# A change to a kernel

A Trainium2 kernel in raw Bass. Each change is traced through the code before it is run; then its result is given, and at the end why.

## The inputs

From the reference program:

~~~python
kernel_name = 'mk_perceiver_d2_seqx_r4_8c0ce6'
~~~

The reference program's inputs, by name, type and shape:

~~~text
x: float32 [2, 256, 256]
ctx_1024: float32 [2, 4096, 256]
mask_1x1xSxS2_ik1: int32 [1, 1, 256, 4096]
L0_xattn_wq: float32 [256, 256]
L0_xattn_wk: float32 [256, 256]
L0_xattn_wv: float32 [256, 256]
L0_xattn_wo: float32 [256, 256]
L0_xattn_rel_bias: float32 [32, 16]
L0_attn_W_in: float32 [256, 1024]
L0_attn_conv_w: float32 [512, 1, 4]
L0_attn_conv_b: float32 [512]
L0_attn_W_x: float32 [512, 33]
L0_attn_A_log: float32 [512, 16]
L0_attn_D_param: float32 [512]
L0_attn_W_out: float32 [512, 256]
L0_ffn_W_r: float32 [256, 256]
L0_ffn_W_k: float32 [256, 256]
L0_ffn_W_v: float32 [256, 256]
L0_ffn_mu_r: float32 [256]
L0_ffn_mu_k: float32 [256]
L1_xattn_Wq: float32 [256, 256]
L1_xattn_bq: float32 [256]
L1_xattn_Wk: float32 [256, 256]
L1_xattn_bk: float32 [256]
L1_xattn_Wv: float32 [256, 256]
L1_xattn_bv: float32 [256]
L1_xattn_Wo: float32 [256, 256]
L1_xattn_bo: float32 [256]
L1_attn_time_decay: float32 [256]
L1_attn_time_first: float32 [256]
L1_attn_key_w: float32 [256, 256]
L1_attn_value_w: float32 [256, 256]
L1_attn_recep_w: float32 [256, 256]
L1_attn_out_w: float32 [256, 256]
L1_ffn_w_gate: float32 [1024, 256]
L1_ffn_w_up: float32 [1024, 256]
L1_ffn_w_down: float32 [256, 1024]
~~~

## The kernel

This version passes the check below. Parts that the changes do not touch are left out, as marked.

~~~python
from contextlib import ExitStack
import numpy as np
import concourse.bass as bass
from concourse import mybir
F32 = mybir.dt.float32
BF16 = mybir.dt.bfloat16
I32 = mybir.dt.int32
ALU = mybir.AluOpType
ACT = mybir.ActivationFunctionType
AX = mybir.AxisListType
B, T, D = 2, 256, 256
S = 4096
H, DH = 16, 16
R = B * T
RT = R // 128
# ... lines 16 to 22 left out
VW = DH + 1
ROWS = 6 * DH
# ... lines 25 to 48 left out
def units_at(L, k, j, part):
    first = total(L, OWN if j >= OWN else 0, j) + sum(UNITS_AT[L][j][:part])
    first, k = (first, k + 2) if j >= OWN else (first + LEAD[L], k + 1)
    return [(k, first + m) for m in range(UNITS_AT[L][j][part] if k < STEPS else 0)]
# ... lines 53 to 61 left out
def build(nc, A, out):
    ctx = ExitStack()
    with ctx:
# ... lines 65 to 67 left out
        def sem(name):
            if name not in sems:
                sems[name] = ctx.enter_context(nc.semaphore(name))
            return sems[name]
        k_dram = [nc.dram_tensor(f"k_parts{L}", (H, 3 * DH, B * S), BF16, kind="Internal").ap() for L in range(2)]
        v_dram = [nc.dram_tensor(f"v_ones{L}", (NG, 128, B * NT * HG * VW), F32, kind="Internal").ap() for L in range(2)]
        q_dram = [nc.dram_tensor(f"q_parts{L}", (3, H * DH, R), BF16, kind="Internal").ap() for L in range(2)]
# ... lines 75 to 77 left out
        xnT = sb("xnT", [128, KC, R], F32)
# ... lines 79 to 85 left out
        stats = sb("stats", [128, RT, 6], F32)
        mv = sb("mv", [128, RT, 2], F32)
        vare = sb("vare", [128, RT], F32)
        nhalf = sb("nhalf", [128, RT], F32)
        rstd = sb("rstd", [128, RT], F32)
        mx = sb("mx", [128, 8, 8], F32)
        mneg = sb("mneg", [128, 8], F32)
        mres = sb("mres", [128, 8], F32)
        mparts = sb("mparts", [128, 3, 8], BF16)
        zr = sb("zr", [128, 64], F32)
        cols = sb("cols", [128, 64], F32)
        fsc = sb("fsc", [128, 48], F32)
        acoef = sb("acoef", [128, DC * NS], F32)
        Kz = [sb(f"Kz{b}", [128, HG, S], BF16) for b in range(B)]
        Tz = sb("Tz", [128, H * 3 * CH], BF16)
        Vz = sb("Vz", [128, B, NT * HG * VW], F32)
        Qz = sb("Qz", [128, H * R], BF16)
        Pz = sb("Pz", [128, 8960], F32)
        OT = sb("OT", [128, NG, R], F32)
        PS = ctx.enter_context(nc.psum_tensor("PS", [128, 8, 512], F32))
        K0, K1 = (Kz[b][:, :, :].rearrange("p h s -> p (h s)").bitcast(F32) for b in range(B))
        Vf = Vz[:, :, :].rearrange("p a b -> p (a b)")
        Qf = Qz[:, :].bitcast(F32)
        OTf = OT[:, :, :].rearrange("p g r -> p (g r)")
        junk = Pz[:, 8192:8960].bitcast(BF16).rearrange("p (a n) -> p a n", a=3)
        def probs(i):
            return Pz[:, 1024 * (i % 4):1024 * (i % 4) + 1024]
        def ctxb(s):
            return Pz[:, 1024 * s:1024 * s + 1024].rearrange("p (k s) -> p k s", k=KC)
        def kb(s, half, part):
            o = 2048 + 1536 * s + 256 * (3 * half + part)
            return Pz[:, o:o + 256].bitcast(BF16)
        def kres(half):
            return Pz[:, 5120 + 512 * half:5632 + 512 * half]
        def vb(s):
            return Pz[:, 6144 + 1088 * s:6144 + 1088 * s + 1088].rearrange("p (g w) -> p g w", g=NG)
        def tile3(zone, o, c, n):
            return zone[:, o:o + c * n].rearrange("p (c n) -> p c n", c=c)
        wk = [tile3(Vf, 0, KC, D), tile3(K0, 0, KC, D)]
        wv = [tile3(Vf, 512, KC, D), tile3(K0, 512, KC, D)]
        wq = [tile3(Vf, 1024, KC, D), tile3(Pz, 1536, KC, D)]
        win = tile3(K0, 1536, KC, 2 * DI)
        wx = tile3(K0, 3584, DC, 2 * NS + 1)
        wout = tile3(K0, 3716, DC, D)
        wr = tile3(Pz, 0, KC, D)
        wkey = tile3(Pz, 512, KC, D)
        wval = tile3(Pz, 1024, KC, D)
        relb = Vf[0:NB, 1600:1600 + H]
        onehot = Vf[0:NB, 1664:1664 + 2 * VEC]
        bvec = OTf[0:H, 128:128 + 2 * VEC]
        bpad = Vf[0:H, 2944:2944 + 128 + 2 * VEC]
        bias_rows = Tz[:, 4 * S:4 * S + 2 * HG * RW].bitcast(F32).rearrange("p (h n) -> p h n", n=RW)
        bias_cols = Tz[:, 4 * S + 2 * HG * RW:4 * S + 2 * HG * (RW + TW)].bitcast(F32).rearrange("p (h n) -> p h n", n=TW)
# ... lines 139 to 145 stand in the diff
        maskTs = Tz[:, 2 * S:4 * S].rearrange("p (i t) -> p i t", i=NT)
        gateq = Tz[:, 4 * S:4 * S + KC * FI].rearrange("p (k n) -> p k n", k=KC)
        upq = Tz[:, 4 * S + KC * FI:4 * S + 2 * KC * FI].rearrange("p (k n) -> p k n", k=KC)
        downq = Tz[:, 4 * S + 2 * KC * FI:4 * S + 2 * KC * FI + FC * D].rearrange("p (k n) -> p k n", k=FC)
        maski = [Pz[:, 4096 + 1024 * s:5120 + 1024 * s].bitcast(I32) for s in range(2)]
        XW = T + 3
        xin = K1[:, 0:DC * B * XW].rearrange("p (m b t) -> p m b t", m=DC, b=B)
        xc = tile3(K1, 2072, DC, R)
        uu = tile3(K1, 4120, DC, R)
        dt = K1[:, 6168:6680]
        abar = [PS[:, 2 + m_ % 2, :] for m_ in range(DC)]
        dbx = [tile3(Vf, 2048, DC, R), tile3(K1, 2072, DC, R)]
        res = tile3(Qf, 0, DC, R)
        Bc = [Qf[:, 2048:2560], Qf[:, 2560:3072]]
        tmp = Qf[:, 3072:3584]
        tmp2 = Qf[:, 3584:4096]
        hc = tile3(OTf, 0, DC, R)
        bcp = Tz[0:96, 24064:24576]
        bt32 = Pz[0:32, 8320:8576].bitcast(BF16)
        yg = tile3(K1, 0, DC, R)
        xcd = hc
        ysum = [PS[:, m_, :] for m_ in range(2)] + \
            [Tz[:, 4 * S + 1024 * m_:4 * S + 1024 * m_ + 1024].bitcast(F32) for m_ in range(2)]
        xr = tile3(Vf, 0, KC, R)
        xk = tile3(Vf, 1024, KC, R)
        rg = tile3(Vf, 2048, RT, D)
        ka = tile3(Qf, 0, KC, R)
        kq = tile3(Qf, 1024, KC, R)
        gated = tile3(Qf, 2048, RT, D)
        CB, CD, CW = 0, 4, 8
        CMR, CMK, CNR, CNK = 24, 26, 28, 30
        CBQ, CBK, CBV = 32, 34, 36
        CTD, CTF, CDP = 40, 42, 44
        def col(c):
            return cols[:, c:c + 1]
        block = ctx.enter_context(nc.Block())
        chain = [0]
        def mark(i_):
            chain[0] += 1
            i_.then_inc(sem("dve_chain"), 1)
        def settle(e):
            e.wait_ge(sem("dve_chain"), chain[0])
        def link(e, i_):
            mark(i_)
            settle(e)
        def kv_load(e, L, i, s):
            e.dma_start(ctxb(s), A["ctxT"][bass.ds(2 * i + s, 1)].rearrange("o p k s -> (o p) k s")).then_inc(sem(f"kv_ctx{s}"), 16)
        def kv_load_ahead(e, L, i, s):
            e.wait_ge(sem("kv_vps"), 2 * (2 * i + s + NCH * L + 1))
            kv_load(e, L, i + 1, s)
        def kv_store(e, L, i, s):
            c = 2 * i + s
            for half in range(2):
                e.wait_ge(sem(f"kv_lo{half}"), c + NCH * L + 2)
                for part in range(3):
                    dst = k_dram[L].rearrange("h (a d) s -> h a d s", a=3)[8 * half:8 * half + 8, part, :, bass.ds(c * CH, CH)]
                    e.dma_start(dst, kb(s, half, part)).then_inc(sem(f"kv_kstored{s}"), 16)
# ... lines 203 to 206 left out
        def kv_pe(e, L, i, s, between=None):
# ... lines 208 to 226 left out
        def kv_value_tile(s, half, st):
            t = 2 * half + st
            to = vb(s).rearrange("p g (t h w) -> p g t h w", t=4, w=VW)[:, :, t, :, 0:DH]
            return to, PS[:, 6, st * D:st * D + D].rearrange("p (g h d) -> p g h d", g=NG, d=DH)
        def kv_act_hi(e, L, i, s, half):
# ... lines 232 to 235 left out
            e.activation(kb(s, half, 0), PS[:, 4 + half, :], ACT.Identity,
                         bias=col(CBK + half) if L else 0.0).then_inc(sem(f"kv_hi{half}"), 1)
# ... lines 238 to 255 left out
        def kv_dve(e, L, i, s, between=None):
            c = 2 * i + s + NCH * L
            for half in range(2):
# ... lines 259 to 262 left out
                if L == 0:
                    e.tensor_tensor(kres(half), PS[:, 4 + half, :], kb(s, half, 0), ALU.subtract)\
                        .then_inc(sem(f"kv_res{half}"), 1)
                else:
                    e.scalar_tensor_tensor(out=kres(half), in0=PS[:, 4 + half, :], scalar=col(CBK + half),
                                           in1=kb(s, half, 0), op0=ALU.add, op1=ALU.subtract)\
# ... lines 269 to 279 left out
        def kv_pool(e, L, i, s):
            c = 2 * i + s + NCH * L
            for half in range(2):
                e.wait_ge(sem(f"kv_mid{half}"), c + 1)
                e.tensor_tensor(kb(s, half, 2), kres(half), kb(s, half, 1), ALU.subtract)\
                    .then_inc(sem(f"kv_lo{half}"), 1)
        def kv_begin(e, L):
            for s in range(2):
                v = vb(s).rearrange("p g (t w) -> p g t w", w=VW)
                for g in range(NG):
                    e.memset(v[:, g, :, DH:VW], 1.0).then_inc(sem("kv_ones"), 1)
            e.wait_ge(sem("kv_ones"), 2 * NG * (L + 1))
        def kv_credits(e):
            for half in range(2):
                e.sem_inc(sem(f"kv_res{half}"), 1)
                e.sem_inc(sem(f"kv_lo{half}"), 1)
            e.sem_inc(sem("kv_vcopied"), 2)
            for s in range(2):
                e.sem_inc(sem(f"kv_kstored{s}"), 96)
                e.sem_inc(sem(f"kv_vstored{s}"), 16)
        def ln_half(e, k, h):
            rows = (2 * h, 2 * h + 1)
            for r in rows:
                mark(e.bn_stats(stats[:, r, :], x[:, r, :]))
            settle(e)
            for r in rows:
                mark(e.bn_aggr(mv[:, r, :], stats[:, r, :]))
            settle(e)
            e.tensor_scalar(vare[:, 2 * h:2 * h + 2], mv[:, 2 * h:2 * h + 2, 1], EPS, None, ALU.add)\
                .then_inc(sem("ln_var"), 1)
        def ln_dve(e, k, transposed=True):
            for r in range(RT):
                if r % 2 == 0:
                    e.wait_ge(sem("ln_rstd"), 2 * k + r // 2 + 1)
                e.tensor_scalar(xn[:, r, :], x[:, r, :], mv[:, r, 0:1], rstd[:, r:r + 1], ALU.subtract, ALU.mult)\
                    .then_inc(sem("ln_norm"), 1)
            if transposed:
                e.wait_ge(sem("ln_tps"), 2 * k + 2)
                e.tensor_copy(xnT[:, 1, :], PS[:, 1, :]).then_inc(sem("ln_T"), 1)
        def ln_pool(e, k):
            for h in range(2):
                e.wait_ge(sem("ln_var"), 2 * k + h + 1)
                e.tensor_tensor(rstd[:, 2 * h:2 * h + 2], vare[:, 2 * h:2 * h + 2], nhalf[:, 2 * h:2 * h + 2], ALU.pow)\
                    .then_inc(sem("ln_rstd"), 1)
        def keep_busy(e, n, bank=6):
            for _ in range(n):
                e.matmul(PS[:, bank, :].rearrange("p (a n) -> p a n", n=128), identb[:, :],
                         identb[:, :].unsqueeze(1).broadcast_to([128, 4, 128]), start=True, stop=True,
                         skip_group_check=True)
        def ln_pe(e, k):
            for r in range(RT):
                e.wait_ge(sem("ln_norm"), RT * k + r + 1)
                for c in range(KC):
                    m = e.transpose(PS[:, c, r * 128:r * 128 + 128], xn[:, r, c * 128:c * 128 + 128], identf[:, :])
                    if r == RT - 1:
                        m.then_inc(sem("ln_tps"), 1)
            if k:
                keep_busy(e, 5)
        def ln_act(e, k):
            e.wait_ge(sem("ln_tps"), 2 * k + 1)
            e.activation(xnT[:, 0, :], PS[:, 0, :], ACT.Identity).then_inc(sem("ln_T"), 1)
        def q_pe(e, L, k):
            e.wait_ge(sem("ln_T"), 2 * (k + 1))
            e.wait_ge(sem(f"ld_wq{L}"), 16)
            for half in range(2):
                for c in range(KC):
# ... lines 346 to 373 stand in the diff
                e.dma_start(to, of).then_inc(sem(f"q_loaded{g}"), 16)
        UBANK = (4, 5, 7)
        def at_group(g, scale, more=0):
            return g[0] * scale + (g[1] * scale + more)
        def at_step(L, g, b, scale, more=0):
            return at_group(g, 2 * scale, (2 * NG * L + b) * scale + more)
        def at_load_keys(e, L, g, b, q):
            w = S // 4
            for rows in (3 * DH, 2 * DH, DH):
                r0 = {3: 0, 2: 3, 1: 5}[rows // DH] * DH
                src = k_dram[L][bass.ds(at_group(g, HG), HG), 0:rows, b * S + q * w:b * S + q * w + w]
                e.dma_start(Kz[b][r0:r0 + rows, :, q * w:q * w + w], src.rearrange("h r s -> r h s"))\
                    .then_inc(sem(f"at_k{b}{q}"), 16)
        def at_load_values(e, L, g, b, q):
            w = QT * HG * VW
            o = b * NT * HG * VW + q * w
            src = v_dram[L][bass.ds(at_group(g, 1), 1), :, o:o + w].rearrange("g p w -> (g p) w")
            e.dma_start(Vz[:, b, q * w:q * w + w], src).then_inc(sem(f"at_v{b}{q}"), 16)
        def at_load(e, L, g, b, also=None):
            for q in range(4):
                e.wait_ge(sem("at_pv"), at_step(L, g, b, NT, QT * (q + 1) + 4 - 2 * NT))
                at_load_keys(e, L, g, b, q)
                at_load_values(e, L, g, b, q)
                if also:
                    also(q)
        def unit_bank(L, k, u):
            return UBANK[bank_turn(L, UNITS * k + u) % 3]
        def rows_bank(L, k):
            return UBANK[(rows_before(L, k) + k) % 3]
        def at_count(L, k, scale, more=0):
            return (STEPS * L + k) * scale + more
        def at_pe_unit(e, L, k, u, bank=None):
            g, b = divmod(k, 2)
            q, hh, tt, c = unit(u)
            if u % (UNITS // 4) == 0:
                e.wait_ge(sem(f"at_k{b}{q}"), 48 * (NG * L + g + 1))
            if b == 0 and u == 0:
                e.wait_ge(sem(f"q_loaded{g}"), 6 * 16 * (L + 1))
            n = UNITS * k + u
            since = (n - DONE[L]) % UNITS if n >= UNITS + DONE[L] else UNITS
            if since == 2:
                e.wait_ge(sem("at_qrows"), at_count(L, k - 1, 2, 2))
            else:
                e.wait_ge(sem("at_seen"), at_count(L, k, UNITS, u + 1 + (since < 2)))
            o = (HG * g + hh) * R + b * T + tt * 128
            e.matmul(PS[:, unit_bank(L, k, u) if bank is None else bank, :], Qz[0:ROWS, o:o + 128],
                     Kz[b][0:ROWS, hh, c * CH:c * CH + CH], start=True, stop=True).then_inc(sem("at_unit"), 1)
        def at_pe_rows(e, L, k):
            e.wait_ge(sem("at_mparts"), at_count(L, k, 1, 1))
            e.wait_ge(sem("at_seen"), at_count(L, 0, UNITS, rows_before(L, k) + 1))
            for hh in range(HG):
                p0 = 96 - 32 * (hh // 2)
                for tt in range(2):
# ... lines 427 to 430 left out
        def at_pe_scores(e, L, k, i):
# ... lines 432 to 435 left out
            for hh in range(HG):
# ... lines 437 to 444 left out
                q = (HG * g + hh) * R + b * T
# ... lines 446 to 461 left out
        def at_pe_units(e, L, k, j, part):
            for kk, u in units_at(L, k, j, part):
                at_pe_unit(e, L, kk, u)
        def at_pe_step(e, L, k):
            for j in range(NT // 2):
                if j == ROWS_AT and k + 1 < STEPS:
                    at_pe_rows(e, L, k + 1)
                for part in range(2):
                    at_pe_units(e, L, k, j, part)
                    if j < NT // 2 - 1:
                        at_pe_scores(e, L, k, 2 * j + 2 + part)
                    elif k + 1 < STEPS:
                        at_pe_scores(e, L, k + 1, part)
# ... lines 475 to 477 left out
                for part in range(2):
                    at_pe_values(e, L, k, 2 * j + part)
        def at_dve_unit(e, L, k, u, bank=None):
# ... lines 481 to 487 left out
            if L == 0 and c == 0:
                o = RW - CH - 128 * (1 - tt)
                e.sem_inc(sem("at_turn"), 1)
                e.tensor_tensor_reduce(bjunk[:, u // 2 % 2, :], ps, bias_rows[:, hh, o:o + CH][:, ::-1], 1.0, LOWEST,
                                       ALU.add, ALU.max, to).then_inc(sem("at_seen"), 1)
            elif L == 0:
                e.tensor_reduce(to, ps, AX.X, ALU.max).then_inc(sem("at_seen"), 1)
            else:
                e.sem_inc(sem("at_turn"), 1)
                e.tensor_tensor_reduce(junk[:, u % 3, :], ps, masks[:, tt, c * CH:c * CH + CH], 1.0, LOWEST,
                                       ALU.add, ALU.max, to).then_inc(sem("at_seen"), 1)
        def at_dve_bias(e, k, i):
# ... lines 500 to 504 left out
            for half in range(2):
                ps = PS[:, 2 * (i % 2) + half, :].rearrange("p (h t) -> p h t", t=T)[:, :, t0:T]
                e.tensor_tensor(ps, ps, bias_cols[:, 2 * half:2 * half + 2, o:o + T - t0][:, :, ::-1], ALU.add)\
                    .then_inc(sem("at_biased"), 1)
        def at_dve_units(e, L, k, j, part):
            for kk, u in units_at(L, k, j, part):
                at_dve_unit(e, L, kk, u)
        def at_dve_step(e, L, k):
            for j in range(NT // 2):
                if j == OWN and k + 1 < STEPS:
                    at_dve_top(e, L, k + 1)
                for part in range(2):
                    at_dve_units(e, L, k, j, part)
                    if L == 0 and j == 0 and part == 0:
                        at_dve_bias(e, k, 2)
                    if L == 0 and j == NT // 2 - 1 and k + 1 < STEPS:
                        at_dve_bias(e, k + 1, part)
                at_dve_units(e, L, k, j, 2)
        def at_dve_top(e, L, k):
# ... lines 524 to 528 left out
            e.tensor_tensor(mres[:, :], mneg[:, :], mparts[:, 0, :], ALU.subtract).then_inc(sem("at_top"), 1)
# ... lines 530 to 532 left out
            e.tensor_tensor(mparts[:, 2, :], mres[:, :], mparts[:, 1, :], ALU.subtract)\
                .then_inc(sem("at_mparts"), 1)
        def at_act_rows(e, L, k):
            g, b = divmod(k, 2)
            e.wait_ge(sem("at_rows"), at_count(L, k, 1, 1))
            for m_ in range(2):
                p0 = 96 - 32 * m_
                o = (HG * g + 2 * m_) * R
                to = Qz[96:99, o:o + 2 * R].rearrange("p (h r) -> p h r", h=2)
# ... lines 542 to 655 left out
        FIN_PARTS = [(g, 0, R) for g in range(NG - 1)] + [(NG - 1, 0, T), (NG - 1, T, R)]
        FIN_ROWS = [(g, r) for g in range(NG) for r in range(RT) if (g, r) < (NG - 1, RT // 2)]
        zwide = Tz[:, 22528:22528 + 2 * R].bitcast(F32)
        def fin_pe_sums(e, L, n):
            g, lo, hi = FIN_PARTS[n]
            e.wait_ge(sem("at_ocopied"), at_count(L, 2 * g + 2 * hi // R, 1, 2))
            e.wait_ge(sem("fin_o"), len(FIN_PARTS) * L + n)
            for r in range((hi - lo) // 128):
                m = e.matmul(PS[:, 7, r * HG:r * HG + HG], OT[:, g, lo + r * 128:lo + r * 128 + 128], zsel[:, :],
                             start=True, stop=True)
            m.then_inc(sem("fin_z"), 1)
        def fin_pe_spread(e, L, n):
            g, lo, hi = FIN_PARTS[n]
            e.wait_ge(sem("fin_zwide"), len(FIN_PARTS) * L + n + 1)
            for r in range((hi - lo) // 128):
# ... lines 671 to 696 left out
        def fin_dve_part(e, L, n):
            g, lo, hi = FIN_PARTS[n]
            w = (hi - lo) // 32
            e.wait_ge(sem("fin_z"), len(FIN_PARTS) * L + n + 1)
            link(e, e.reciprocal(zr[:, 0:w], PS[:, 7, 0:w]))
            e.tensor_copy(zwide[:, 0:hi - lo].rearrange("p (a m) -> p a m", m=32),
# ... lines 703 to 706 left out
            o = OT[:, g, lo:hi]
            i_ = e.tensor_tensor(o, o, PS[:, 7, 0:hi - lo], ALU.mult)
            if L == 1:
                link(e, i_)
                i_ = e.tensor_scalar(o, o, col(CBV + g), None, ALU.add)
# ... lines 712 to 717 left out
        def fin_dve_add(e, L, rr):
            e.wait_ge(sem("fin_proj"), RT * L + 2 * rr + 2)
            xx = x[:, 2 * rr:2 * rr + 2, :]
            mark(e.tensor_tensor(xx, xx, PS[:, 4 + rr, :].rearrange("p (r d) -> p r d", r=2), ALU.add))
        def fin_dve(e, L):
            fin_dve_add(e, L, 0)
            fin_dve_part(e, L, 4)
            settle(e)
            ln_half(e, 1 + 3 * L, 0)
            fin_dve_add(e, L, 1)
            settle(e)
# ... lines 729 to 738 left out
        def proj_dve(e, name, k):
            for rr in range(RT // 2):
                e.wait_ge(sem("rows_proj"), PROJ[name] + 2 * rr + 2)
                xx = x[:, 2 * rr:2 * rr + 2, :]
                link(e, e.tensor_tensor(xx, xx, PS[:, 2 + rr, :].rearrange("p (r d) -> p r d", r=2), ALU.add))
# ... lines 744 to 855 left out
        def ssm_pool(e):
# ... lines 857 to 868 left out
            def slot(i, s, more=True):
# ... lines 870 to 873 left out
                e.tensor_tensor(ysum[3], ysum[3], hc[:, 3, :], ALU.add).then_inc(sem("ssm_hfree3"), 1)
# ... lines 875 to 878 left out
        def ssm_dve(e):
            e.wait_ge(sem("ssm_pad"), 1)
            for j in range(4):
                for m_ in range(DC):
                    src = xin[:, m_, :, j:j + T]
                    to = xc[:, m_, :].rearrange("p (b t) -> p b t", b=B)
                    if j == 0:
                        e.wait_ge(sem("ssm_xr"), m_ + 1)
                        e.tensor_scalar(to, src, col(CW + 4 * m_), col(CB + m_), ALU.mult, ALU.add)\
                            .then_inc(sem("ssm_conv"), 1)
                    else:
                        e.wait_ge(sem("ssm_conv"), DC * (j - 1) + m_ + 1)
                        e.scalar_tensor_tensor(out=to, in0=src, scalar=col(CW + 4 * m_ + j), in1=to,
                                               op0=ALU.mult, op1=ALU.add).then_inc(sem("ssm_conv"), 1)
            for m_ in range(DC):
                to, done = (xcd[:, m_, :], "ssm_xcd") if m_ < 2 else (ysum[m_], f"ssm_hfree{m_}")
                e.wait_ge(sem("ssm_xc"), m_ + 1)
                e.tensor_scalar(to, xc[:, m_, :], col(CD + m_), None, ALU.mult).then_inc(sem(done), 1)
# ... lines 897 to 900 left out
            link(e, e.tensor_tensor(bcr, PS[0:32, 3, :], bcp[0:32, :], ALU.subtract))
            e.tensor_copy(bcp[32:64, :], bcr).then_inc(sem("ssm_bcp"), 1)
            link(e, e.tensor_copy(bt32, bcr))
            e.tensor_tensor(bcp[64:96, :], bcr, bt32, ALU.subtract).then_inc(sem("ssm_bcp"), 1)
            e.wait_ge(sem("ssm_ln"), 1)
            e.scalar_tensor_tensor(out=dt, in0=PS[:, 2, :], scalar=0.0, in1=tmp, op0=ALU.max, op1=ALU.add)\
# ... lines 907 to 913 left out
            def scans(n, s):
                for m_ in range(DC):
                    e.wait_ge(sem("ssm_abar"), 4 * n + m_ + 1)
                    e.wait_ge(sem("ssm_bfree"), 4 * (n + 2) + m_ + 1)
                    e.tensor_tensor_scan(dbx[s][:, m_, :], abar[m_], dbx[s][:, m_, :], 0.0, ALU.mult, ALU.add)\
# ... lines 919 to 925 left out
            def slot(i, s, more=True):
# ... lines 927 to 930 left out
                e.tensor_tensor(ysum[2], ysum[2], hc[:, 2, :], ALU.add).then_inc(sem("ssm_hfree2"), 1)
# ... lines 932 to 947 left out
        def mix_dve(e):
            e.wait_ge(sem("ln_T"), 6)
            for c in range(KC):
                mark(e.tensor_scalar(xr[:, c, :], xnT[:, c, :], col(CMR + c), None, ALU.mult))
                mark(e.tensor_scalar(xk[:, c, :], xnT[:, c, :], col(CMK + c), None, ALU.mult))
            settle(e)
            for c in range(KC):
                for j, (to, mu) in enumerate(((xr, CNR), (xk, CNK))):
                    tb = to[:, c, :].rearrange("p (b t) -> p b t", b=B)
                    xb = xnT[:, c, :].rearrange("p (b t) -> p b t", b=B)
                    e.scalar_tensor_tensor(out=tb[:, :, 1:T], in0=xb[:, :, 0:T - 1], scalar=col(mu + c), in1=tb[:, :, 1:T],
                                           op0=ALU.mult, op1=ALU.add).then_inc(sem("mix_x"), 1)
# ... lines 960 to 962 left out
            for rr in range(RT // 2):
# ... lines 964 to 966 left out
                link(e, e.tensor_tensor(to, rg[:, 2 * rr:2 * rr + 2, :], PS[:, 2 + rr, :].rearrange("p (r d) -> p r d", r=2),
                                        ALU.mult))
                xx = x[:, 2 * rr:2 * rr + 2, :]
                link(e, e.tensor_tensor(xx, xx, to, ALU.add))
# ... lines 971 to 998 left out
        wval1 = tile3(K0, 0, KC, D)
        wrec1 = tile3(K0, 512, KC, D)
        wout1 = tile3(K0, 1024, KC, D)
        AW = T + 1
        e1, e2, e1b, e2b, rden = (tile3(K0, 1536 + 512 * j, KC, T) for j in range(5))
        pp = K0[:, 4096:4096 + KC * AW].rearrange("p (c t) -> p c t", c=KC)
        bb = K0[:, 4612:4612 + KC * AW].rearrange("p (c t) -> p c t", c=KC)
        ww = tile3(K0, 5128, KC, T)
        pmx = tile3(K0, 5640, KC, T)
        zeros = K0[:, 6152:6152 + T]
        dpb = tile3(K0, 6408, KC, T)
        den = tile3(K0, 6920, KC, T)
        aa = K1[:, 0:KC * B * AW].rearrange("p (c b t) -> p c b t", c=KC, b=B)
        rs = tile3(K1, 1032, KC, R)
        d1 = tile3(K1, 2056, KC, R)
        t1 = tile3(K1, 3080, KC, R)
        t2 = tile3(K1, 4104, KC, R)
# ... lines 1016 to 1019 left out
        def tm_dve_exponents(e, n):
            def step(i_):
                link(e, i_)
# ... lines 1023 to 1025 left out
            if n < KC:
# ... lines 1027 to 1029 left out
                step(e.tensor_scalar(dpb[:, c, :], zeros, col(CDP + c), None, ALU.add))
                step(e.tensor_tensor_scan(pp[:, c, 1:AW], dpb[:, c, :], zeros, pp[:, c, 0:1], ALU.add, ALU.add))
            else:
                k, c = divmod(n - KC, KC)
                ct, fa, fb_ = ((CTF, e1, e2), (CTD, e1b, e2b))[k]
                step(e.tensor_scalar(ww[:, c, :], pp[:, c, 0:T], col(ct + c), None, ALU.add))
                step(e.tensor_tensor(pmx[:, c, :], pp[:, c, 0:T], ww[:, c, :], ALU.max))
                step(e.tensor_tensor(fa[:, c, :], pp[:, c, 0:T], pmx[:, c, :], ALU.subtract))
                step(e.tensor_tensor(fb_[:, c, :], ww[:, c, :], pmx[:, c, :], ALU.subtract))
            if n == 3 * KC - 1:
                e.sem_inc(sem("tm_exponents"), 1)
        def tm_dve_decay(e):
            def step(i_):
                link(e, i_)
            e.wait_ge(sem("tm_factors"), 4)
            for c in range(KC):
                step(e.tensor_tensor_scan(bb[:, c, 1:AW], e1b[:, c, :], e2b[:, c, :], 0.0, ALU.mult, ALU.add))
                step(e.tensor_tensor(den[:, c, :], e1[:, c, :], bb[:, c, 0:T], ALU.mult))
                step(e.tensor_tensor(den[:, c, :], den[:, c, :], e2[:, c, :], ALU.add))
                step(e.tensor_scalar(den[:, c, :], den[:, c, :], 1e-6, None, ALU.add))
# ... lines 1050 to 1073 left out
        def tm_dve(e):
            link(e, e.memset(aa[:, :, :, 0:1], 0.0))
            def did(i_):
                mark(i_)
                return chain[0]
            def needs(n):
                e.wait_ge(sem("dve_chain"), n)
# ... lines 1081 to 1086 left out
            def scan(c, b):
                needs(made[c])
                return did(e.tensor_tensor_scan(aa[:, c, b, 1:AW], e1b[:, c, :], d1[:, c, b * T:b * T + T], 0.0,
                                                ALU.mult, ALU.add))
# ... lines 1091 to 1093 left out
            def with_own(c, n):
                needs(n)
                return did(e.tensor_tensor(t1[:, c, :], t1[:, c, :], t2[:, c, :], ALU.add))
# ... lines 1097 to 1121 left out
        def wq_pool(e):
            for j in range(3):
                e.wait_ge(sem("wq_scale"), j + 1)
                w = wst[j]
                e.tensor_scalar(w, w, wscale[:, j:j + 1], ROUND, ALU.mult, ALU.add).then_inc(sem("wq_round"), 1)
                e.wait_ge(sem("wq_round"), 2 * j + 1)
                e.tensor_scalar(w, w, -ROUND, 1.0, ALU.add, ALU.mult).then_inc(sem("wq_round"), 1)
# ... lines 1129 to 1137 left out
        def wq_dve(e, j):
            e.wait_ge(sem("wq_ps"), 3)
            e.tensor_scalar(wmean[:, j:j + 1], PS[:, 6, 256 + j:257 + j], 1.0 / (D * FI), EPS, ALU.mult, ALU.max)\
                .then_inc(sem("dve_chain"), 1)
            chain[0] += 1
            settle(e)
            e.reciprocal(wscale[:, j:j + 1], wmean[:, j:j + 1]).then_inc(sem("wq_scale"), 1)
        xa = tile3(K0, 0, RT, D)
# ... lines 1146 to 1150 left out
        hqT = [K1[:, 512 * j:512 * j + 512].bitcast(BF16).rearrange("p (k t) -> p k t", k=FC) for j in range(2)]
        y = tile3(Qf, 0, RT, D)
# ... lines 1153 to 1155 left out
        def ff_dve(e):
            def step(i_):
                link(e, i_)
# ... lines 1159 to 1165 left out
            for h in range(2):
                for r in (2 * h, 2 * h + 1):
                    mark(e.tensor_scalar(xa[:, r, :], xn[:, r, :], xrs[:, r:r + 1], ROUND, ALU.mult, ALU.add))
                settle(e)
# ... lines 1170 to 1185 left out
            def rounded(r):
# ... lines 1187 to 1190 left out
                step(e.tensor_scalar(ha, hf[r], hrs, ROUND, ALU.mult, ALU.add))
# ... lines 1192 to 1206 left out
        def ff_dve_out(e, r):
            s = r % 2
            e.wait_ge(sem("ff_down"), r + 1)
            e.scalar_tensor_tensor(out=y[:, r, :], in0=PS[:, 4 * s + 1, 0:D], scalar=dsc[:, r:r + 1], in1=x[:, r, :],
                                   op0=ALU.mult, op1=ALU.add).then_inc(sem("ff_y"), 1)
# ... lines 1212 to 1244 left out
                if r >= 2:
                    keep_busy(e, 4, 2)
                e.wait_ge(sem("ff_hqT"), r + 1)
                for c in range(FC):
                    m = e.matmul(PS[:, 4 * s + 1, 0:D], hqT[s][:, c, :], downq[:, c, :], start=(c == 0), stop=(c == FC - 1))
                m.then_inc(sem("ff_down"), 1)
            for r in range(RT):
                up(r)
            for r in range(RT):
                down(r)
        def ff_act(e):
            minus_round = col(51)
            table_of(e, ACT.Silu)
            for h in range(2):
                e.wait_ge(sem("ff_clip"), h + 1)
                e.activation(xq[:, 2 * h:2 * h + 2, :], xa[:, 2 * h:2 * h + 2, :], ACT.Identity, bias=minus_round)\
                    .then_inc(sem("ff_quant"), 1)
            def hidden(r):
                e.wait_ge(sem("ff_clip"), r + 3)
                if r >= 2:
                    e.wait_ge(sem("ff_htps"), r - 1)
                e.activation(hq[r % 2], ha, ACT.Identity, bias=minus_round).then_inc(sem("ff_quant"), 1)
            e.wait_ge(sem("ff_scales"), 1)
            def silu(r):
                s = r % 2
                e.wait_ge(sem("ff_gate"), r + 1)
                e.activation(hf[r], PS[:, 4 * s:4 * s + 2, :].rearrange("p a n -> p (a n)"), ACT.Silu,
                             scale=gsc[:, r:r + 1]).then_inc(sem("ff_silu"), 1)
            silu(0)
            silu(1)
            silu(2)
            hidden(0)
            silu(3)
            for r in range(RT):
                s = r % 2
                e.wait_ge(sem("ff_htps"), r + 1)
                if r >= 2:
                    e.wait_ge(sem("ff_down"), r - 1)
                e.activation(hqT[s].rearrange("p k t -> p (k t)"), PS[:, 4 * s, :].bitcast(BF16), ACT.Identity)\
                    .then_inc(sem("ff_hqT"), 1)
                if r + 1 < RT:
                    hidden(r + 1)
        @block.sync
        def _(sp):
            sp.dma_start(x[:, :, :], A["x"]).then_inc(sem("ld_x"), 16)
            kv_load(sp, 0, 0, 0)
            kv_load(sp, 0, 0, 1)
            for i in range(NCH // 2):
                for s in range(2):
                    if i < NCH // 2 - 1:
                        kv_load_ahead(sp, 0, i, s)
                    kv_store(sp, 0, i, s)
                    if (i, s) == (2, 0):
# ... lines 1298 to 1304 stand in the diff
                    q_load(sp, 0, 0)
                if i >= 2:
                    for s in range(2):
                        sp.wait_ge(sem(f"kv_kstored{s}"), 96 * i)
                    at_load_keys(sp, 0, (0, 0), (i - 2) // 4, (i - 2) % 4)
                if i == 6:
                    bias_load_cols(sp, (0, 0), first=True)
            for s in range(2):
                sp.wait_ge(sem(f"kv_kstored{s}"), 96 * 9)
                sp.wait_ge(sem(f"kv_vstored{s}"), 16 * 9)
            for q in range(2):
                at_load_values(sp, 0, (0, 0), 0, q)
                at_load_keys(sp, 0, (0, 0), 1, 2 + q)
            for b, q in ((0, 2), (0, 3), (1, 0), (1, 1), (1, 2), (1, 3)):
                at_load_values(sp, 0, (0, 0), b, q)
            for g in range(1, NG):
                q_load(sp, 0, g)
            at_load_all_and_masks(sp)
            sp.wait_ge(sem("at_pv"), NT * (2 * NG - 1) + 4)
            for name, to in (("wk1", wk[1]), ("wv1", wv[1]), ("win", win), ("wx", wx), ("wout", wout)):
                sp.dma_start(to, A[name]).then_inc(sem("ld_mid"), 16)
            sp.wait_ge(sem("at_ocopied"), 2 * NG + 2)
            kv_load(sp, 1, 0, 0)
            kv_load(sp, 1, 0, 1)
            sp.wait_ge(sem("fin_proj"), RT)
            for j in range(HG):
                sp.dma_start(wo_pad[32 * j:32 * j + DH, :, :], A["wo1"][j]).then_inc(sem("ld_wo1"), 16)
            with sp.Fori(0, 7) as i:
                for s in range(2):
                    kv_load_ahead(sp, 1, i, s)
                    kv_store(sp, 1, i, s)
            for s in range(2):
                kv_store(sp, 1, 7, s)
            for s in range(2):
                sp.wait_ge(sem(f"kv_kstored{s}"), 96 * 17)
                sp.wait_ge(sem(f"kv_vstored{s}"), 16 * 17)
            for name, to in (("wkey", wkey), ("wr", wr), ("wval", wval), ("bo", bo_row)):
                sp.dma_start(to, A[name]).then_inc(sem("ld_mix"), 16)
            sp.dma_start(wq[1], A["wq1"]).then_inc(sem("ld_wq1"), 16)
            sp.wait_ge(sem("rows_proj"), PROJ["ssm"] + RT)
            sp.wait_ge(sem("mask_done"), 16)
            for q in range(4):
# ... lines 1347 to 1354 stand in the diff
            for g in range(1, NG):
                q_load(sp, 1, g)
            for q in range(4):
                at_load_values(sp, 1, (0, 0), 1, q)
            at_load_all(sp)
            sp.wait_ge(sem("at_pv"), NT * (4 * NG - 1) + 4)
            for name, to in (("tm_val", wval1), ("tm_rec", wrec1), ("tm_out", wout1)):
                sp.dma_start(to, A[name]).then_inc(sem("ld_tm"), 16)
            for r in range(RT):
                sp.wait_ge(sem("ff_y"), r + 1)
                sp.dma_start(out[r], y[:, r, :]).then_inc(sem("stored"), 16)
            sp.wait_ge(sem("stored"), 16 * RT)
        @block.gpsimd
        def _(pool):
            kv_credits(pool)
            kv_begin(pool, 0)
            at_begin(pool)
            pool.memset(nhalf[:, :], -0.5).then_inc(sem("c_pool"), 1)
            pool.memset(onesf[:, :], 1.0).then_inc(sem("c_pool"), 1)
            pool.memset(wo_pad[:, :, :], 0.0).then_inc(sem("c_pool"), 1)
            pool.wait_ge(sem("c_pool"), 3)
            ln_pool(pool, 0)
            with pool.Fori(0, NCH // 2) as i:
                for s in range(2):
                    kv_pool(pool, 0, i, s)
            mask_pool(pool)
            pool.wait_ge(sem("at_ocopied"), 2 * NG + 2)
            kv_begin(pool, 1)
            ln_pool(pool, 1)
            ssm_pool(pool)
            ln_pool(pool, 2)
            ln_pool(pool, 3)
            wq_pool(pool)
            ln_pool(pool, 4)
            ln_pool(pool, 5)
        @block.scalar
        def _(act):
            act.dma_start(identf[:, :], A["ident"]).then_inc(sem("ld_ident"), 16)
            act.dma_start(wq[0], A["wq0"]).then_inc(sem("ld_wq0"), 16)
            act.dma_start(wk[0], A["wk0"]).then_inc(sem("ld_wkv0"), 16)
            act.dma_start(wv[0], A["wv0"]).then_inc(sem("ld_wkv0"), 16)
            act.dma_start(relb, A["rel_bias"]).then_inc(sem("ld_small"), 16)
            act.dma_start(onehot, A["onehot"]).then_inc(sem("ld_small"), 16)
            act.dma_start(OTf[:, 0:128], A["flip"]).then_inc(sem("ld_small"), 16)
            act.dma_start(cols[:, 0:46], A["cols"]).then_inc(sem("ld_small"), 16)
            act.dma_start(zsel[:, :], A["zsel"]).then_inc(sem("ld_small"), 16)
            act.dma_start(bcself[:, :], A["bcsel"]).then_inc(sem("ld_small"), 16)
            act.dma_start(acoef[:, :], A["alog"]).then_inc(sem("ld_small"), 16)
            act.wait_ge(sem("c_pool"), 3)
            for j in range(HG):
                act.dma_start(wo_pad[32 * j:32 * j + DH, :, :], A["wo0"][j]).then_inc(sem("ld_wo0"), 16)
            ln_act(act, 0)
# ... lines 1407 to 1413 stand in the diff
                    at_act_ones(act, s, i - 4)
            act.wait_ge(sem("ld_small"), 16 * 7)
            act.activation(acoef[:, :], acoef[:, :], ACT.Exp).then_inc(sem("c_exp"), 1)
            at_act(act, 0)
            ln_act(act, 1)
            ssm_act(act)
            ln_act(act, 2)
            mix_act(act)
            ln_act(act, 3)
            wq_act(act)
            at_act(act, 1)
            ln_act(act, 4)
            tm_act(act)
            ff_act(act)
        @block.vector
        def _(dve):
            mark(dve.memset(col(51), -ROUND))
            dve.wait_ge(sem("ld_ident"), 16)
            dve.tensor_copy(identb[:, :], identf[:, :]).then_inc(sem("c_identb"), 1)
            dve.wait_ge(sem("ld_x"), 16)
            ln_half(dve, 0, 0)
# ... lines 1435 to 1441 stand in the diff
            link(dve, dve.memset(bpad[:, 0:128], 0.0))
            dve.tensor_scalar(bpad[:, 128:128 + 2 * VEC], bvec, bvec[:, 0:1], None, ALU.subtract).then_inc(sem("bias_made"), 1)
            kv_dve(dve, 0, 1, 0)
            kv_dve(dve, 0, 1, 1)
            dve.wait_ge(sem("ld_small"), 16 * 7)
            dve.tensor_copy(bcsel[:, :], bcself[:, :]).then_inc(sem("c_dve"), 1)
            mark(dve.tensor_scalar(cols[:, CNR:CNR + 4], cols[:, CMR:CMR + 4], -1.0, 1.0, ALU.mult, ALU.add))
            link(dve, dve.tensor_scalar(cols[:, CDP:CDP + 2], cols[:, CTD:CTD + 2], 0.0, None, ALU.max))
            with dve.Fori(2, 4) as i:
                for s in range(2):
                    kv_dve(dve, 0, i, s)
            for i in range(4, 8):
                for s in range(2):
                    kv_dve(dve, 0, i, s, early_units(at_dve_unit, dve, i, s, (0, 2, 5, 6, 8)))
            dve.wait_ge(sem("c_exp"), 1)
            dve.tensor_scalar(acoef[:, :], acoef[:, :], -1.0, None, ALU.mult).then_inc(sem("c_dve"), 1)
            dve.wait_ge(sem("kv_vcopied"), 4 * NCH + 2)
            dve.memset(PS[:, 6, 0:T], 0.0).then_inc(sem("at_zero"), 1)
            at_dve(dve, 0)
            fin_dve_early(dve, 0)
            fin_dve(dve, 0)
            ln_dve(dve, 1)
            ssm_dve(dve)
# ... lines 1465 to 1471 stand in the diff
                mark(dve.tensor_tensor(x[:, r, :], x[:, r, :], bo_row, ALU.add))
            for j in range(3):
                wq_dve(dve, j)
            dve.wait_ge(sem("kv_vcopied"), 8 * NCH + 2)
            dve.memset(PS[:, 6, 0:T], 0.0).then_inc(sem("at_zero"), 1)
            at_dve(dve, 1)
            fin_dve_early(dve, 1)
            tm_dve_decay(dve)
            fin_dve(dve, 1)
            ln_dve(dve, 4)
            tm_dve(dve)
            ln_dve(dve, 5, transposed=False)
            ff_dve(dve)
        @block.tensor
        def _(pe):
            pe.wait_ge(sem("c_identb"), 1)
            ln_pe(pe, 0)
            q_pe(pe, 0, 0)
# ... lines 1490 to 1496 stand in the diff
                m = pe.matmul(PS[0:H, bank, 0:w], relb, onehot[:, c:c + w], start=True, stop=True)
            m.then_inc(sem("bias_ps"), 1)
            with pe.Fori(1, 4) as i:
                for s in range(2):
                    kv_pe(pe, 0, i, s)
            for i in range(4, 8):
                for s in range(2):
                    kv_pe(pe, 0, i, s, early_units(at_pe_unit, pe, i, s, (0, 2, 4, 6, 8)))
            pe.wait_ge(sem("at_zero"), 1)
            pe.wait_ge(sem("kv_res0"), NCH + 1)
            pe.wait_ge(sem("kv_res1"), NCH + 1)
            at_pe(pe, 0)
            fin_pe(pe, 0)
            ln_pe(pe, 1)
            ssm_pe(pe)
            ln_pe(pe, 2)
            mix_pe(pe)
            ln_pe(pe, 3)
            q_pe(pe, 1, 3)
            for j in range(3):
                wq_pe(pe, j)
            pe.wait_ge(sem("at_zero"), 2)
            pe.wait_ge(sem("mask_done"), 16)
            at_pe(pe, 1)
            fin_pe(pe, 1)
            ln_pe(pe, 4)
            tm_pe(pe)
            ff_pe(pe)
def bias_buckets():
    n = np.arange(VEC)
    rel = (3 * 128 - 1) - n
    nb = NB // 2
    exact = nb // 2
    rp = np.abs(rel)
    far = np.log(np.maximum(rp, 1).astype(np.float32) / np.float32(exact)) / np.float32(np.log(128 / exact))
    large = np.minimum(exact + (far * np.float32(nb - exact)).astype(np.int32), nb - 1)
    return (rel > 0) * nb + np.where(rp < exact, rp, large)
def kernel(**inputs):
    import numpy as _np
    import concourse.bacc as _bacc
    from concourse import mybir as _mybir
    from concourse.bass_utils import run_bass_kernel_spmd as _run
    a = {k: _np.asarray(v) for k, v in inputs.items()}
    def halves(w, n):
        return w.reshape(n, 128, -1).transpose(1, 0, 2)
    def column(v, n):
        return v.reshape(n, 128).T
    def padded_bv(v):
        o = _np.zeros((4, 32, NG), _np.float32)
        o[:, 0:DH, :] = v.reshape(NG, HG, DH).transpose(1, 2, 0)
        return o.reshape(128, NG)
    def heads(w):
        return w.reshape(NG, HG, DH, D).transpose(1, 2, 0, 3)
# ... lines 1550 to 1563 left out
    zsel[_np.arange(HG) * 32 + DH, _np.arange(HG)] = 1.0
# ... lines 1565 to 1599 left out
~~~

## The check

Each version is built for the chip and then run in the instruction-level simulator with its race detector on. The run must end, and the outputs must be finite and agree with the reference within bounds. A version can fail by a data race, a semaphore race, a deadlock, NaN or inf, wrong values, a read of memory that it has not written, or a refusal by the build. The simulator fills memory that was never written with NaN and refuses most reads of bytes that still belong to an earlier tile.

## Change 1, to the kernel above

~~~diff
--- before.py
+++ after.py
@@ -139,7 +139,7 @@
         bjunk = Pz[:, 8320:8320 + CH].bitcast(BF16).rearrange("p (a n) -> p a n", a=2)
         qf = [tile3(K1, 0, 2, R), tile3(Pz, 2048, 2, R)]
         qr = [tile3(K1, 1024, 2, R), tile3(Pz, 3072, 2, R)]
-        qpart = [[tile3(z, o + 512 * a, 2, R // 2).bitcast(BF16) for a in range(3)] for z, o in ((K1, 2048), (Qf, 0))]
+        qpart = [[tile3(z, o + 512 * a, 2, R // 2).bitcast(BF16) for a in range(3)] for z, o in ((K1, 2048), (Vf, 2208))]
         bo_row = Pz[:, 8640:8896]
         maskall = Tz[:, 0:4 * S]
         masks = Tz[:, 0:2 * S].rearrange("p (t s) -> p t s", t=2)
@@ -346,28 +346,28 @@
                     m = e.matmul(PS[:, 2 + half, :], wq[L][:, c, half * 128:half * 128 + 128], xnT[:, c, :],
                                  start=(c == 0), stop=(c == KC - 1))
                 m.then_inc(sem("q_ps"), 1)
-        def q_dve(e, L):
-            for half in range(2):
-                e.wait_ge(sem("q_ps"), 2 * L + half + 1)
-                if L == 0:
-                    mark(e.tensor_copy(qf[L][:, half, :], PS[:, 2 + half, :]))
-                else:
-                    mark(e.tensor_scalar(qf[L][:, half, :], PS[:, 2 + half, :], col(CBQ + half), float(DH) ** -0.5,
-                                         ALU.add, ALU.mult))
-            settle(e)
-            e.tensor_copy(qpart[L][0], qf[L]).then_inc(sem("q_part"), 1)
-            e.wait_ge(sem("q_part"), 3 * L + 1)
-            link(e, e.tensor_tensor(qr[L], qf[L], qpart[L][0], ALU.subtract))
-            e.tensor_copy(qpart[L][1], qr[L]).then_inc(sem("q_part"), 1)
-            e.wait_ge(sem("q_part"), 3 * L + 2)
-            e.tensor_tensor(qpart[L][2], qr[L], qpart[L][1], ALU.subtract).then_inc(sem("q_part"), 1)
-        def q_store(e, L):
+        def q_dve(e, L, half):
+            e.wait_ge(sem("q_ps"), 2 * L + half + 1)
+            f, r = qf[L][:, half, :], qr[L][:, half, :]
+            hi, mid, lo = (qpart[L][a][:, half, :] for a in range(3))
+            done = sem(f"q_part{half}")
+            if L == 0:
+                link(e, e.tensor_copy(f, PS[:, 2 + half, :]))
+            else:
+                link(e, e.tensor_scalar(f, PS[:, 2 + half, :], col(CBQ + half), float(DH) ** -0.5, ALU.add, ALU.mult))
+            e.tensor_copy(hi, f).then_inc(done, 1)
+            e.wait_ge(done, 3 * L + 1)
+            link(e, e.tensor_tensor(r, f, hi, ALU.subtract))
+            e.tensor_copy(mid, r).then_inc(done, 1)
+            e.wait_ge(done, 3 * L + 2)
+            e.tensor_tensor(lo, r, mid, ALU.subtract).then_inc(done, 1)
+        def q_store(e, L, half):
             for part in range(3):
-                e.wait_ge(sem("q_part"), 3 * L + part + 1)
-                e.dma_start(q_dram[L][part].rearrange("(h p) r -> p h r", h=2), qpart[L][part])\
-                    .then_inc(sem("q_stored"), 16)
+                e.wait_ge(sem(f"q_part{half}"), 3 * L + part + 1)
+                e.dma_start(q_dram[L][part, 128 * half:128 * half + 128, :], qpart[L][part][:, half, :])\
+                    .then_inc(sem(f"q_stored{half}"), 16)
         def q_load(e, L, g):
-            e.wait_ge(sem("q_stored"), 3 * 16 * (L + 1))
+            e.wait_ge(sem(f"q_stored{g // 2}"), 3 * 16 * (L + 1))
             for rows, part in enumerate([0, 0, 0, 1, 1, 2]):
                 to = Qz[DH * rows:DH * rows + DH, HG * R * g:HG * R * g + HG * R].rearrange("p (h r) -> p h r", h=HG)
                 of = q_dram[L][part, HG * DH * g:HG * DH * g + HG * DH, :].rearrange("(h d) r -> d h r", d=DH)
@@ -1298,7 +1298,8 @@
                         sp.wait_ge(sem("bias_stored"), 16)
                         bias_load_rows(sp, (0, 0), first=True)
                 if i == 0:
-                    q_store(sp, 0)
+                    for half in range(2):
+                        q_store(sp, 0, half)
                 if i == 1:
                     sp.wait_ge(sem("bias_made"), 1)
                     sp.dma_start(bias_dram, bpad).then_inc(sem("bias_stored"), 16)
@@ -1347,8 +1348,9 @@
                 at_load_keys(sp, 1, (0, 0), 0, q)
             for j in range(3):
                 wq_load(sp, j)
-            q_store(sp, 1)
+            q_store(sp, 1, 0)
             q_load(sp, 1, 0)
+            q_store(sp, 1, 1)
             for q in range(4):
                 at_load_values(sp, 1, (0, 0), 0, q)
                 at_load_keys(sp, 1, (0, 0), 1, q)
@@ -1407,7 +1409,8 @@
             with act.Fori(0, 4) as i:
                 for s in range(2):
                     kv_act(act, i, s)
-            act.wait_ge(sem("q_stored"), 3 * 16)
+            for half in range(2):
+                act.wait_ge(sem(f"q_stored{half}"), 3 * 16)
             for i in range(4, 8):
                 for s in range(2):
                     kv_act(act, i, s)
@@ -1435,7 +1438,8 @@
             ln_half(dve, 0, 1)
             ln_dve(dve, 0)
             kv_dve(dve, 0, 0, 0)
-            q_dve(dve, 0)
+            for half in range(2):
+                q_dve(dve, 0, half)
             kv_dve(dve, 0, 0, 1)
             dve.wait_ge(sem("bias_ps"), 1)
             link(dve, dve.tensor_copy(bvec, PS[0:H, 0:3, :].rearrange("p a n -> p (a n)")[:, 0:2 * VEC]))
@@ -1465,7 +1469,8 @@
             ln_dve(dve, 2)
             mix_dve(dve)
             ln_dve(dve, 3)
-            q_dve(dve, 1)
+            for half in range(2):
+                q_dve(dve, 1, half)
             dve.wait_ge(sem("ln_norm"), 4 * RT)
             dve.wait_ge(sem("ld_mix"), 16 * 4)
             for r in range(RT):
@@ -1490,7 +1495,8 @@
             pe.wait_ge(sem("ld_wkv0"), 32)
             kv_pe(pe, 0, 0, 0)
             kv_pe(pe, 0, 0, 1)
-            pe.wait_ge(sem("q_part"), 1)
+            pe.wait_ge(sem("q_part0"), 1)
+            pe.wait_ge(sem("q_part1"), 1)
             pe.wait_ge(sem("ld_small"), 16 * 7)
             for bank, c in enumerate(range(0, 2 * VEC, 512)):
                 w = min(512, 2 * VEC - c)
~~~

### Trace

1. The diff, hunk by hunk.
- `qpart`: the layer-1 parts move from `(Qf, 0)` to `(Vf, 2208)`. Layer 0 stays at K1 2048.
- `q_dve(e, L, half)`: one half per call, with semaphores `q_part0` and `q_part1`; the steps are f, hi, r, mid, lo.
- `q_store(e, L, half)`: three [128, 512] stores into `q_dram`, counted on `q_stored{half}`.
- `q_load`: waits on `q_stored{g // 2}` only.
- SP, layer 0: both halves stored at i == 0. SP, layer 1: store half 0, load group 0, store half 1.
- ACT: waits for both `q_stored` semaphores before i = 4.
- DVE: two loops over `half`. PE: waits on `q_part0` and `q_part1` before the bias matmuls.

2. Sizes. `padded_bv` fills `o[:, 0:DH, :]` of a [4, 32, NG] array from (HG, DH, NG), so HG = 4 and NG = 4. `maskTs` splits 2*S = 8192 as NT by T = 256, so NT = 32. One batch of Vz is 32*4*17 = 2176 fp32 columns, and Vf has 4352. The new parts take 2208 to 2208 + 3*512 = 3744: inside Vf, and wholly in batch 1's part. Each `tile3(..., 2, 256).bitcast(BF16)` is [128, 2, 512], so `[:, half, :]` is [128, 512], matching `f`. Plain SBUF operands on DVE are legal here, and the start is 4-byte aligned.

3. Does the store keep the row order? The old pattern `"(h p) r -> p h r", h=2` put half h at rows 128h to 128h+127, and the new slice is exactly that. Group g loads rows 64g to 64g+63, so groups 0 and 1 need half 0, groups 2 and 3 half 1: `g // 2` matches.

4. Counts. Layer 0 puts three DMAs of 16 on each `q_stored{half}`, giving 48; layer 1 reaches 96. The wait `3 * 16 * (L + 1)` asks for the full 48 or 96, so no partial sum of several DMAs releases it. The Trainium skill's DMA page says only the full increment means the data landed. `q_part{half}` climbs 1, 2, 3, then 4, 5, 6, from DVE alone; the waits `3 * L + part + 1` match.

5. DVE dependencies inside one half. f is linked before hi; hi is waited through `done` at 3L+1 before r; r is linked before mid; mid is waited at 3L+2 before lo. Each read-after-write has a semaphore, one of the cures that the Trainium skill's Vector page names. Half 1 uses disjoint columns of f, r and parts.

6. Layer 1: who else has Vf 2208..3744 before the DVE writes? `rg` covers 2048..3072; `dbx[0]` covers 2048..4096. `rg` is read by DVE in `link(e, e.tensor_tensor(to, rg[...], ...))`, settled before `q_dve(dve, 1, half)`. `dbx[0]` belongs to the state-space phase, whose result reaches x through `rows_proj` before `mix_dve`. `xr` and `xk` end at 2048. The staging `wst` is on omitted lines, but the batch loads into Vz follow `wq_load` with no printed wait on the wq work, so staging in Vz would already be unsafe in the passing version.

7. Who overwrites the parts afterwards? After `q_store(sp, 1, 1)`, SP loads batch 0 values, columns 0 to 2175, below 2208. Batch 1 values start at 2176 and q = 0 runs to 2719, over the parts. Before them stand `for g in range(1, NG): q_load(sp, 1, g)`. At g = 1 the wait is `q_stored0` >= 96; at g = 2 and 3 it is `q_stored1` >= 96. All six stores have therefore finished reading; closed.

8. Why Qf no longer serves: `q_load(sp, 1, 0)` now runs before half 1 is stored and writes Qz 0..2047 in bf16, that is Qf 0..1023. The old parts would be hit; in Vf they are not. Qf there formerly held `ka`. Its mix readers precede the normalisation `ln_dve(dve, 3)`, which precedes `q_part0` in layer 1, so the load follows them.

9. Layer 0: can keys overwrite K1 2048..3584 before half 1 is stored? SP at i == 1 now waits only for `q_stored0` in `q_load(sp, 0, 0)`. At i = 6, `at_load_keys` with b = 1, q = 0 writes, for hh = 1, K1 columns 2048..2559, including half 1 of part 0. SP has no direct wait on `q_stored1` there. It does wait for `kv_kstored{s}` >= 96*6 = 576: credit 96 plus five iterations, so i = 4 is stored. That store needs `kv_lo`, hence Pool's wait on `kv_mid` and ACT's `kv_hi` of i = 4. ACT waits for both `q_stored0` and `q_stored1` >= 48 before its i = 4 loop. The order carries through, and `at_act_ones` is also behind that ACT wait.

10. PE's bias matmuls write banks 0 to 2. Bank 2 is read by half 0 and bank 3 by half 1 of `q_dve`. `q_part0` >= 1 comes after the linked copy out of bank 2; `q_part1` >= 1 does the same for bank 3. DVE needs only `q_ps`, issued earlier by PE, so no cycle arises.

11. Layer 1, Pz: `qf[1]` and `qr[1]` lie in 2048..4095, later written as probabilities. Could ACT write `probs(3)` while half 1's lo still reads `qr`? `q_loaded0` no longer implies half 1. PE's `at_pe(pe, 1)` follows `at_zero` >= 2, from a DVE memset issued after lo, with settled operations in between. The Trainium skill says the DVE queue is strict FIFO and the next op does not start until the pipe empties, so lo's reads are over by the memset's completion.

12. Deadlock on SP in layer 1: it waits for `q_stored0`, then `q_part1`. DVE produces `q_part1` without waiting for SP. No cycle. The printed old users of `q_part` and `q_stored` are all converted; an old name on an omitted line cannot be excluded.

13. Weighing. No printed access is left unordered. The riskiest new access is the layer-0 key load into K1 at i = 6 after the weakened `q_load`, closed by ACT's wait on both `q_stored` semaphores; next is the Vf home, closed by `q_load` of groups 2 and 3. The remaining doubt is step 11's ordering as the detector sees it, and omitted lines. The forecast is a pass.

Verdict before the run: it passes the check (chance of passing: 84 in 100).

### Result

The version passed the check.

## Why change 1 passed

A near version failed with a data race:

~~~text
RaceCondition: Single-core race (core 0)
WRITE(Qz) without proper synchronization with prior op READ(Qz) which is DVE instruction #1060, but this WRITE is only synchronized with DVE instructions through #1057. The current op is SDMA packets on HWDGE queue of SP (qSPDynamicHW) engines 0,1,2,3,4,5,6,7,8,9,10,11,12,13,14,15 (#472 on engine 0).
Prior Instruction I-6345 : DVE TensorTensor wait:S[q_part1]>=4 out=[dt.float32@Pz_set+3584:[[8960, 128], [1, 512]]] in=[dt.float32@Pz_set+2560:[[8960, 128], [1, 512]], dt.bfloat16@Qz_set+512:[[8192, 128], [1, 512]]] op=AluOpType.subtract  update:S[dve_chain]++1
[cut]
~~~

From that version to this one:

~~~diff
--- before.py
+++ after.py
@@ -140,5 +140,5 @@
         qf = [tile3(K1, 0, 2, R), tile3(Pz, 2048, 2, R)]
         qr = [tile3(K1, 1024, 2, R), tile3(Pz, 3072, 2, R)]
-        qpart = [[tile3(z, o + 512 * a, 2, R // 2).bitcast(BF16) for a in range(3)] for z, o in ((K1, 2048), (Qf, 0))]
+        qpart = [[tile3(z, o + 512 * a, 2, R // 2).bitcast(BF16) for a in range(3)] for z, o in ((K1, 2048), (Vf, 2208))]
         bo_row = Pz[:, 8640:8896]
         maskall = Tz[:, 0:4 * S]
~~~

The likeliest break was the early `q_load(sp, 1, 0)`, issued before half 1 is stored. Its only query wait is `q_stored{g // 2}`, so it waits for half 0 alone. It writes Qz columns 0 to 2047, which are Qf 0 to 1023.

In the near version `qpart[1]` stood at `(Qf, 0)`. Half 1 of part 0 is then Qz bf16 columns 512 to 1023. The message names that pair: DVE #1060, the subtract behind `S[q_part1]>=4`, reads `Qz_set+512` and `Pz_set+2560` (half 1 of `qf[1]`), and the SP queue's DMA writes Qz, synchronized only through DVE #1057. That subtract is `link(e, e.tensor_tensor(r, f, hi, ALU.subtract))`.

`(Vf, 2208)` moves the parts to Vf 2208 to 3743, so the load no longer touches them. The batch-0 value loads end at 2175. Batch 1, from 2176, is loaded after groups 1 to 3, whose waits ask for 96 on both `q_stored0` and `q_stored1`: all six layer-1 stores have landed.

The deciding rule comes from the code and the message: `q_stored0` counts only half 0's stores, so a wait on it does not order half 1's reads. The race on a chip is not run.

The trace in hindsight. Step 8 decided it, with step 7 closing the new home.

Step 11: "the next op does not start until the pipe empties" is too strong; the Trainium skill's Vector page adds that a next op that is not held starts earlier.

Step 12: "without waiting for SP" is false: `q_ps` follows `ld_wq1`, which SP starts. That DMA is issued earlier, so no cycle arises.

Step 6 on `wst`, step 8 on the readers of `ka` and step 9 on the route from `kv_hi` through Pool rested partly on left-out lines. The pass settles, for the simulator, the doubts about staging, step 11's ordering and old semaphore names.

To carry over. When a wait is split by half so that a load may start early, check whether the load's destination overlaps scratch that the other half still reads, including through views with another name and dtype.
